# Separate per-slot source-index buffers for the second layer's gathers in a two-layer GNN kernel

A Trainium2 kernel in raw Bass, reviewed for correctness before it was run.

## The reference

~~~python
import numpy as np
import jax
import jax.numpy as jnp
def _softmax(x, axis=-1):
    return jax.nn.softmax(x, axis=axis)
def _gelu(x):
    return jax.nn.gelu(x, approximate=True)
def _silu(x):
    return jax.nn.silu(x)
def _sigmoid(x):
    return jax.nn.sigmoid(x)
def _layernorm(x, axis=-1, eps=1e-05):
    m = jnp.mean(x, axis=axis, keepdims=True)
    v = jnp.var(x, axis=axis, keepdims=True)
    return (x - m) / jnp.sqrt(v + eps)
def _scatter_add(tgt, idx, src, axis=0):
    return tgt.at[idx].add(src)
def _segment_sum(src, seg, n):
    return jax.ops.segment_sum(src, seg, n)
kernel_name = 'mk_gnn_resnorm_d2_gnn_r32_22548a'
def setup_inputs(seed: int=0):
    np.random.seed(seed)
    _w = jnp.asarray
    def _rec_inputs():
        import jax
        import jax.numpy as jnp
        _gk = jax.random.key(seed)
        x = -0.0009044 + 1 * jax.random.normal(jax.random.fold_in(_gk, 1), (3125, 32), jnp.float32)
        src = jax.random.randint(jax.random.fold_in(_gk, 2), (50000,), 0, 3125, jnp.int32)
        dst = jnp.minimum((3125 * jax.random.uniform(jax.random.fold_in(_gk, 3), (50000,)) ** 2.0).astype(jnp.int32), 99999)
        _o = jnp.argsort(dst, stable=True)
        src = src[_o]
        dst = dst[_o]
        edge_attr_16 = 0.000196303 + 1.00016 * jax.random.normal(jax.random.fold_in(_gk, 13), (50000, 16), jnp.float32)
        edge_attr_4 = 0.00109026 + 0.999989 * jax.random.normal(jax.random.fold_in(_gk, 14), (50000, 4), jnp.float32)
        edge_attr_8 = jax.random.uniform(jax.random.fold_in(_gk, 15), (50000, 8), jnp.float32, 0.0, 1)
        return (x, src, dst, edge_attr_16, edge_attr_4, edge_attr_8)
    x, src, dst, edge_attr_16, edge_attr_4, edge_attr_8 = _rec_inputs()
    def _L0_gnn_setup():
        import jax, jax.numpy as jnp
        import numpy as np
        N = 50000
        E = 50000
        D_IN = 32
        D_EF = 16
        D_H = 64
        D_MSG = 32
        D_UP = 32
        def mlp2(h, W1, b1, W2, b2):
            return jax.nn.relu(h @ W1 + b1) @ W2 + b2
        key = jax.random.key(seed)
        ks = jax.random.split(key, 10)
        s = 0.05
        return {'x': jax.random.normal(ks[0], (N, D_IN), dtype=jnp.float32), 'degrees': jax.random.uniform(ks[1], (N, 1), dtype=jnp.float32), 'edge_features': jax.random.normal(ks[2], (E, D_EF), dtype=jnp.float32), 'W1m': jax.random.normal(ks[3], (2 * D_IN + D_EF, D_H), dtype=jnp.float32) * s, 'b1m': jnp.zeros((D_H,), dtype=jnp.float32), 'W2m': jax.random.normal(ks[4], (D_H, D_MSG), dtype=jnp.float32) * s, 'b2m': jnp.zeros((D_MSG,), dtype=jnp.float32), 'W1u': jax.random.normal(ks[5], (D_IN + D_MSG, D_H), dtype=jnp.float32) * s, 'b1u': jnp.zeros((D_H,), dtype=jnp.float32), 'W2u': jax.random.normal(ks[6], (D_H, D_UP), dtype=jnp.float32) * s, 'b2u': jnp.zeros((D_UP,), dtype=jnp.float32), 'edge_index': jax.random.randint(ks[7], (2, E), 0, N, dtype=jnp.int64)}
    _L0_gnn_all = _L0_gnn_setup()
    _L0_gnn_in = {k: v for k, v in _L0_gnn_all.items() if k in ('W1m', 'b1m', 'W2m', 'b2m', 'W1u', 'b1u', 'W2u', 'b2u')}
    del _L0_gnn_all
    def _L1_gnn_setup():
        import jax, jax.numpy as jnp
        import numpy as np
        MUL = 8
        INV_SQRT3 = float(1.0 / np.sqrt(3.0))
        A_SCALAR = float(np.sqrt(1.0 / 128.0))
        A_VECTOR = float(np.sqrt(3.0 / 128.0))
        SQRT2 = float(np.sqrt(2.0))
        N_NODES, N_EDGES, NUM_BASIS, HIDDEN = (50000, 25000, 8, 256)
        WEIGHT_NUMEL = 4 * MUL * MUL
        k = jax.random.split(jax.random.key(seed), 7)
        node_features = jax.random.normal(k[0], (N_NODES, 4 * MUL), jnp.float32)
        edge_src = jax.random.randint(k[1], (N_EDGES,), 0, N_NODES)
        edge_dst = jax.random.randint(k[2], (N_EDGES,), 0, N_NODES)
        edge_sh = jax.random.normal(k[3], (N_EDGES, 4), jnp.float32)
        edge_scalars = jax.random.uniform(k[4], (N_EDGES, NUM_BASIS), jnp.float32)
        fc_w1 = jax.random.normal(k[5], (NUM_BASIS, HIDDEN), jnp.float32)
        fc_w2 = jax.random.normal(k[6], (HIDDEN, WEIGHT_NUMEL), jnp.float32)
        return dict(node_features=node_features, edge_src=edge_src, edge_dst=edge_dst, edge_sh=edge_sh, edge_scalars=edge_scalars, fc_w1=fc_w1, fc_w2=fc_w2)
    _L1_gnn_all = _L1_gnn_setup()
    _L1_gnn_in = {k: v for k, v in _L1_gnn_all.items() if k in ('fc_w1', 'fc_w2')}
    del _L1_gnn_all
    return {'x': x, 'src': src, 'dst': dst, 'edge_attr_16': edge_attr_16, 'edge_attr_4': edge_attr_4, 'edge_attr_8': edge_attr_8, 'L0_gnn_W1m': _L0_gnn_in['W1m'], 'L0_gnn_b1m': _L0_gnn_in['b1m'], 'L0_gnn_W2m': _L0_gnn_in['W2m'], 'L0_gnn_b2m': _L0_gnn_in['b2m'], 'L0_gnn_W1u': _L0_gnn_in['W1u'], 'L0_gnn_b1u': _L0_gnn_in['b1u'], 'L0_gnn_W2u': _L0_gnn_in['W2u'], 'L0_gnn_b2u': _L0_gnn_in['b2u'], 'L1_gnn_fc_w1': _L1_gnn_in['fc_w1'], 'L1_gnn_fc_w2': _L1_gnn_in['fc_w2']}
def reference(x, src, dst, edge_attr_16, edge_attr_4, edge_attr_8, L0_gnn_W1m, L0_gnn_b1m, L0_gnn_W2m, L0_gnn_b2m, L0_gnn_W1u, L0_gnn_b1u, L0_gnn_W2u, L0_gnn_b2u, L1_gnn_fc_w1, L1_gnn_fc_w2):
    import jax
    import jax.numpy as jnp
    def _L0_gnn_ref(x, degrees, edge_features, W1m, b1m, W2m, b2m, W1u, b1u, W2u, b2u, edge_index):
        import jax, jax.numpy as jnp
        import numpy as np
        N = 50000
        E = 50000
        D_IN = 32
        D_EF = 16
        D_H = 64
        D_MSG = 32
        D_UP = 32
        def mlp2(h, W1, b1, W2, b2):
            return jax.nn.relu(h @ W1 + b1) @ W2 + b2
        src = edge_index[0]
        dst = edge_index[1]
        x_i = x[dst]
        x_j = x[src]
        msg_in = jnp.concatenate([x_i, x_j, edge_features], axis=-1)
        msgs = mlp2(msg_in, W1m, b1m, W2m, b2m)
        agg = jax.ops.segment_sum(msgs, dst, num_segments=x.shape[0])
        upd_in = jnp.concatenate([x, agg], axis=-1)
        return mlp2(upd_in, W1u, b1u, W2u, b2u)
    def _L1_gnn_ref(node_features, edge_src, edge_dst, edge_sh, edge_scalars, fc_w1, fc_w2):
        import jax, jax.numpy as jnp
        import numpy as np
        MUL = 8
        INV_SQRT3 = float(1.0 / np.sqrt(3.0))
        A_SCALAR = float(np.sqrt(1.0 / 128.0))
        A_VECTOR = float(np.sqrt(3.0 / 128.0))
        SQRT2 = float(np.sqrt(2.0))
        N_NODES, N_EDGES, NUM_BASIS, HIDDEN = (50000, 25000, 8, 256)
        WEIGHT_NUMEL = 4 * MUL * MUL
        N = node_features.shape[0]
        E = edge_src.shape[0]
        h = jax.nn.relu(edge_scalars @ (fc_w1 * (1.0 / np.sqrt(NUM_BASIS)))) * SQRT2
        w = (h @ (fc_w2 * (1.0 / np.sqrt(HIDDEN)))).reshape(E, 4, MUL, MUL)
        x = node_features[edge_src]
        s1 = x[:, :MUL]
        v1 = x[:, MUL:].reshape(E, MUL, 3)
        s2 = edge_sh[:, 0]
        v2 = edge_sh[:, 1:4]
        out_s = A_SCALAR * (jnp.einsum('eu,euw->ew', s1 * s2[:, None], w[:, 0]) + INV_SQRT3 * jnp.einsum('eui,ei,euw->ew', v1, v2, w[:, 1]))
        out_v = A_VECTOR * INV_SQRT3 * (jnp.einsum('eu,euw,ei->ewi', s1, w[:, 2], v2) + jnp.einsum('eui,euw->ewi', v1 * s2[:, None, None], w[:, 3]))
        edge_features = jnp.concatenate([out_s, out_v.reshape(E, 3 * MUL)], axis=1)
        node_out = jax.ops.segment_sum(edge_features, edge_dst, num_segments=N)
        return node_out * (1.0 / np.sqrt(E / N))
    edge_index = jnp.stack([src, dst])
    deg = jnp.maximum(jax.ops.segment_sum(jnp.ones(dst.shape, jnp.float32), dst, num_segments=3125), 1.0)
    deg_isqrt = deg ** (-0.5)
    x = _layernorm(x + _L0_gnn_ref(x, deg_isqrt[:, None], edge_attr_16, L0_gnn_W1m, L0_gnn_b1m, L0_gnn_W2m, L0_gnn_b2m, L0_gnn_W1u, L0_gnn_b1u, L0_gnn_W2u, L0_gnn_b2u, edge_index), axis=-1)
    x = _layernorm(x + _L1_gnn_ref(x, src, dst, edge_attr_4, edge_attr_8, L1_gnn_fc_w1, L1_gnn_fc_w2), axis=-1)
    return x
_drawn_inputs = setup_inputs
def setup_inputs(seed=0):
    import zlib
    import numpy as np
    out = dict(_drawn_inputs(seed))
    spreads = {'L0_gnn_b1m': (0.0, 0.1),
     'L0_gnn_b2m': (0.0, 0.1),
     'L0_gnn_b1u': (0.0, 0.339),
     'L0_gnn_b2u': (0.0, 0.1)}
    factors = {'edge_attr_16': 3.157}
    for name, (base, spread) in spreads.items():
        noise = np.random.default_rng([zlib.crc32(name.encode()), seed]).standard_normal(out[name].shape)
        drawn = base * np.exp(spread * noise) if base else spread * noise
        out[name] = jnp.asarray(drawn.astype(out[name].dtype))
    for name, factor in factors.items():
        out[name] = (out[name] * factor).astype(out[name].dtype)
    return out
~~~

## The kernel before

This version failed with a data race:

~~~text
RaceCondition: Single-core race (core 0)
WRITE(src_i0) without proper synchronization with prior op READ(src_i0) that updates gathered00 to 1552, but this WRITE only waited on gathered00 >= 1536. The current op is SDMA packets on HWDGE queue of SP (qSPDynamicHW) engines 0,1,2,3,4,5,6,7,8,9,10,11,12,13,14,15 (#402 on engine 0).
Prior Instruction I-455 :  PL DMACopy out=[dt.float32@gat00_set:[[256, 128], [1, 64]]] in=[dt.float32@src_table_set:[[64, 3328], [1, 64]], dt.int32@src_i0_set:[[4, 128], [1, 1]], R[Pool_last_index_453]] queue=qPoolDynamic mode=Copy oob_is_err=True cce_op=AluOpType.bypass single_packet=False ant_dge_precooked=False  update:S[gathered00]+=16
Current Instruction I-269 :  SP DMACopy wait:S[msgs]>=R[SP_tmp_266] out=[dt.int32@src_i0_set:[[4, 128], [1, 4]]] in=[dt.int32@in_src_g_set:[[4, 128], [1, 4]]] queue=qSPDynamicHW mode=Copy oob_is_err=True cce_op=AluOpType.bypass single_packet=False ant_dge_precooked=True  update:S[src1_in0]+=16
~~~

~~~python
from contextlib import ExitStack
import numpy as np
import concourse.bass as bass
from concourse import mybir
ALU = mybir.AluOpType
ACT = mybir.ActivationFunctionType
AX_X = mybir.AxisListType.X
F32 = mybir.dt.float32
BF16 = mybir.dt.bfloat16
I32 = mybir.dt.int32
P = 128
N, D = 3125, 32
E = 50000
TILES = 4
GE = TILES * P
NG = -(-E // GE)
EP = NG * GE
DEF, DEA, DES = 16, 4, 8
WIN = P - DEF
NO_DST = 1 << 20
OFF_TABLE = 3200
NB = -(-(OFF_TABLE + WIN) // P)
NT = NB * P
HB = NB // 2
DH = 64
HID = 256
MUL = 8
NCH = -(-NT // 512)
SLOTS = 4
LEAD = 2
ROUNDS = (NG - LEAD) // SLOTS
SPLIT = 3
KS = SPLIT * SPLIT * DES
EC = EP // 16
EPS = 1e-5
HSCALE = float(np.sqrt(2.0) / (np.sqrt(DES) * np.sqrt(HID)))
OSCALE = float(1.0 / np.sqrt(E / N))
C_S = float(np.sqrt(1.0 / 128.0)) * HSCALE * OSCALE
C_V = float(np.sqrt(3.0 / 128.0) / np.sqrt(3.0)) * HSCALE * OSCALE
C_S3 = C_S / float(np.sqrt(3.0))
MAX_SWEEPS = -(-N // WIN)
assert LEAD + ROUNDS * SLOTS == NG and N <= OFF_TABLE and NB == 2 * HB
class Group:
    def __init__(self, p, i, c):
        self.p, self.i, self.c = p, i, c
        self.slot = c % SLOTS
    def back(self, n):
        return Group(self.p, self.i, self.c - n)
    @property
    def at(self):
        return self.i * SLOTS + self.c
    def count(self, more):
        return self.p * NG + self.i * SLOTS + (self.c + 1 + more)
    def filled(self, each):
        uses = len(range(self.slot, NG, SLOTS))
        return self.p * (uses * each) + self.i * each + (self.c // SLOTS + 1) * each
def sweep(eng, p, step, drain):
    for c in range(LEAD):
        step(Group(p, 0, c))
    with eng.Fori(0, ROUNDS) as i:
        for c in range(LEAD, LEAD + SLOTS):
            step(Group(p, i, c))
    drain(Group(p, 0, NG))
def gnn_program(nc, x_t, x_rows, src_g, dst_row, dst_tiles, ef_t, sh_tiles, es_t,
                W1m, b1m, W2m_t, b2m, W1u, b1u, W2u, b2u, fc_w1, fc_w2, fold_rows, out):
    with ExitStack() as ctx:
        def sb(name, shape, dt=F32):
            return ctx.enter_context(nc.sbuf_tensor(name, shape, dt))
        def sem(name):
            return ctx.enter_context(nc.semaphore(name))
        def sems(name):
            return [sem(f"{name}{s}") for s in range(SLOTS)]
        src_table = nc.dram_tensor("src_table", [NT, DH], F32).ap()
        dst_table = nc.dram_tensor("dst_table", [NT, DH], F32).ap()
        x1_table = nc.dram_tensor("x1_table", [NT, D], F32).ap()
        es_stack = nc.dram_tensor("es_stack", [KS, EP], BF16).ap()
        range_rows = nc.dram_tensor("range_rows", [NG, 2], I32).ap()
        upd_hid = sb("upd_hid", [DH + 1, NT])
        xt1 = upd_hid
        upd_in = sb("upd_in", [P, NT])
        sums1 = sb("sums1", [P, NT])
        tables = sb("tables", [P, 2, NB, DH])
        x_nm = sb("x_nm", [P, NB, D])
        y = sb("y", [P, NB, D])
        yy = sb("yy", [P, NB, D])
        total = sb("total", [P, NB])
        squares = sb("squares", [P, NB])
        eps = sb("eps", [P, 1])
        std = sb("std", [P, NB])
        rstd = sb("rstd", [P, NB])
        x1 = sb("x1", [P, NB, D])
        out_sb = sb("out_sb", [P, NB, D])
        w_tab = sb("w_tab", [D + 1, 2 * DH])
        w_msg_t = sb("w_msg_t", [D, DH + 1])
        w_upd_a = sb("w_upd_a", [D, DH])
        w_upd = sb("w_upd", [P, DH])
        b_upd = sb("b_upd", [DH, 1])
        w_out = sb("w_out", [DH + 1, D])
        w1s = sb("w1s", [KS, HID], BF16)
        w1f = sb("w1f", [DES, HID])
        w1p = [sb(f"w1p{n}", [DES, HID], BF16) for n in range(SPLIT)]
        w2 = sb("w2", [P, 2, HID])
        fold = sb("fold", [P, D])
        iota_i = sb("iota_i", [P, P], I32)
        iota = sb("iota", [P, P])
        part_i = sb("part_i", [P, 1], I32)
        part = sb("part", [P, 1])
        dst_g = sb("dst_g", [NG, GE], I32)
        dst_in = sb("dst_in", [NG, GE])
        ranges = sb("ranges", [NG, 2], I32)
        range_row = sb("range_row", [1, NG, 2], I32)
        spans = sb("spans", [1, NG])
        span = sb("span", [1, 1])
        windows = sb("windows", [1, 1])
        reached = sb("reached", [1, MAX_SWEEPS])
        sweeps = sb("sweeps", [1, 1], I32)
        range_all = sb("range_all", [P, NG, 2], I32)
        base = sb("base", [P, NG])
        base_at = sb("base_at", [1, NG], I32)
        shift = sb("shift", [P, 1])
        node_of = sb("node_of", [P, NG])
        dst_l = sb("dst_l", [P, NG, TILES], I32)
        rel = sb("rel", [P, NG, TILES])
        neg_rel = sb("neg_rel", [P, NG, TILES])
        es = sb("es", [P, EC])
        esp = [sb(f"esp{n}", [P, EC], BF16) for n in range(SPLIT)]
        sh = sb("sh", [P, NG * TILES, DEA])
        sh8 = sb("sh8", [P, NG * TILES, 2 * DEA])
        src_i = [sb(f"src_i{s}", [P, TILES], I32) for s in range(SLOTS)]
        dst_b = [sb(f"dst_b{s}", [P, GE], I32) for s in range(SLOTS)]
        hot_t = [sb(f"hot_t{s}", [P, GE]) for s in range(SLOTS)]
        hot = [sb(f"hot{s}", [P, TILES, WIN]) for s in range(SLOTS)]
        d_win = [sb(f"d_win{s}", [P, DH]) for s in range(SLOTS)]
        gat0 = [sb(f"gat0{s}", [P, TILES, DH]) for s in range(SLOTS)]
        pre = [sb(f"pre{b}", [P, TILES, DH]) for b in range(2)]
        hid = [sb(f"hid{b}", [P, TILES, DH + 1]) for b in range(2)]
        gat1 = [sb(f"gat1{s}", [P, TILES, D]) for s in range(SLOTS)]
        es_in = [sb(f"es_in{s}", [KS, GE], BF16) for s in range(SLOTS)]
        hid1 = [sb(f"hid1{b}", [P, 2, GE]) for b in range(2)]
        away = sb("away", [P, TILES, WIN])
        feat = [sb(f"feat{b}", [P, TILES, 5 * MUL]) for b in range(2)]
        vv = sb("vv", [P, TILES, 3, MUL])
        pa = sb("pa", [P, TILES, 2 * MUL * MUL])
        pv = sb("pv", [P, TILES, 4, MUL * MUL])
        msg = [sb(f"msg{b}", [P, TILES, 2 * D]) for b in range(2)]
        x1_by_i = sb("x1_by_i", [P, NB, D])
        big = [ctx.enter_context(nc.psum_tensor(f"big{n}", [P, 1024], F32)) for n in range(3)]
        small = [ctx.enter_context(nc.psum_tensor(f"small{n}", [P, 512], F32)) for n in range(2)]
        banks = [b[:, 512 * h:512 * h + 512] for b in big for h in range(2)] + [s[:, :] for s in small]
        pre_ps = [big[2][:, 0:TILES * DH], big[2][:, 512:512 + TILES * DH]]
        hid_ps = big[2]
        w_ps = [b[:, :].rearrange("p (t n) -> p t n", t=TILES) for b in big[0:2]]
        x_in, tab_w, upd_w, dst_grouped, dst_by_tile, es_loaded, mlp1_w, sh_loaded = (
            sem(n) for n in ("x_in", "tab_w", "upd_w", "dst_grouped", "dst_by_tile", "es_loaded", "mlp1_w",
                             "sh_loaded"))
        cleared, nodes_in, ef_w, iotas, table_ps, table_act, table_dve = (
            sem(n) for n in ("cleared", "nodes_in", "ef_w", "iotas", "table_ps", "table_act", "table_dve"))
        src_table_out, dst_table_out, ranges_set, ranges_out, range_row_in, range_all_in = (
            sem(n) for n in ("src_table_out", "dst_table_out", "ranges_set", "ranges_out", "range_row_in",
                             "range_all_in"))
        sweeps_set, windows_set, es_cast, es_rest, es_parts_out, w1_parts, w1_stacked = (
            sem(n) for n in ("sweeps_set", "windows_set", "es_cast", "es_rest", "es_parts_out", "w1_parts",
                             "w1_stacked"))
        dve_chain = sem("dve_chain")
        window_base, sh_scaled, hot_away, vec_feats, vec_prods, vec_sums, scaled_feats = (
            sem(n) for n in ("window_base", "sh_scaled", "hot_away", "vec_feats", "vec_prods", "vec_sums",
                             "scaled_feats"))
        shifted = sem("shifted")
        tab_zero, scal_feats, indices_seen = sem("tab_zero"), sem("scal_feats"), sem("indices_seen")
        src_in, dstb_in, pre_in, gathered0, es_landed, gathered1 = (
            sems(n) for n in ("src_in", "dstb_in", "pre_in", "gathered0", "es_landed", "gathered1"))
        src1_in = sems("src1_in")
        hot_ready, pre_mm, pre_sum, relu0, seg0, added0 = (
            sem(n) for n in ("hot_ready", "pre_mm", "pre_sum", "relu0", "seg0", "added0"))
        upd_mm, upd_w_mm, upd_w_set, upd_relu, y_mm, centred, squared, var_set, std_set, x1_set, x1_out = (
            sem(n) for n in ("upd_mm", "upd_w_mm", "upd_w_set", "upd_relu", "y_mm", "centred", "squared", "var_set", "std_set", "x1_set",
                             "x1_out"))
        hid_mm, relu1, w_mm, prods, hot1, msgs, seg1, added1 = (
            sem(n) for n in ("hid_mm", "relu1", "w_mm", "prods", "hot1", "msgs", "seg1", "added1"))
        fold_mm, out_set, out_done = (sem(n) for n in ("fold_mm", "out_set", "out_done"))
        block = ctx.enter_context(nc.Block())
        @block.sync
        def _(sp):
            sp.dma_start(dst_g[:, :], dst_row.rearrange("(g e) -> g e", g=NG)).then_inc(dst_grouped, 16)
            sp.dma_start(xt1[0:D + 1, :], x_t).then_inc(x_in, 16)
            sp.dma_start(dst_l[:, :, :].rearrange("p g t -> p (g t)"), dst_tiles).then_inc(dst_by_tile, 16)
            sp.wait_ge(ranges_set, 2)
            sp.dma_start(range_rows, ranges[:, :]).then_inc(ranges_out, 16)
            sp.wait_ge(ranges_out, 16)
            sp.dma_start(range_row[:, :, :], range_rows.rearrange("(a g) r -> a g r", a=1)).then_inc(range_row_in, 16)
            sp.dma_start(range_all[:, :, :].rearrange("p g r -> p (g r)"),
                         range_rows.rearrange("g r -> (g r)").partition_broadcast(P)).then_inc(range_all_in, 16)
            for d in d_win:
                sp.dma_start(d[WIN:P, :], W1m[2 * D:2 * D + DEF, :]).then_inc(ef_w, 16)
            sp.wait_ge(sweeps_set, 1)
            n_sweeps = sp.value_load(sweeps[0:1, 0:1], min_val=1, max_val=MAX_SWEEPS)
            def load0(g):
                sp.wait_ge(pre_sum, g.count(0))
                sp.dma_start(src_i[g.slot][:, :], src_g[bass.ds(g.at, 1), :, :].rearrange("a p t -> (a p) t")).then_inc(src_in[g.slot], 16)
                sp.dma_start(dst_b[g.slot][:, :],
                             dst_row[bass.ds(g.at * GE, GE)].partition_broadcast(P)).then_inc(dstb_in[g.slot], 16)
                sp.dma_start(hot_t[g.slot][WIN:P, :], ef_t[:, bass.ds(g.at * GE, GE)]).then_inc(pre_in[g.slot], 16)
                first = sp.value_load(base_at[0:1, bass.ds(g.at, 1)], min_val=0, max_val=OFF_TABLE)
                sp.dma_start(d_win[g.slot][0:WIN, :], dst_table[bass.ds(first, WIN), :]).then_inc(pre_in[g.slot], 16)
            sp.wait_ge(dst_table_out, 16)
            with sp.Fori(0, n_sweeps) as p:
                sp.wait_ge(windows_set, p + 1)
                sweep(sp, p, load0, lambda g: None)
            sp.wait_ge(es_parts_out, 16 * SPLIT * SPLIT)
            def load1(g):
                sp.wait_ge(msgs, g.count(0))
                sp.dma_start(src_i[g.slot][:, :], src_g[bass.ds(g.at, 1), :, :].rearrange("a p t -> (a p) t")).then_inc(src1_in[g.slot], 16)
                sp.dma_start(es_in[g.slot][:, :], es_stack[:, bass.ds(g.at * GE, GE)]).then_inc(es_landed[g.slot], 16)
            with sp.Fori(0, n_sweeps) as p:
                sweep(sp, p, load1, lambda g: None)
            sp.wait_ge(out_set, 1)
            full = N // NB
            sp.dma_start(out[0:full * NB, :].rearrange("(p b) f -> p (b f)", b=NB),
                         out_sb[0:full, :, :].rearrange("p b f -> p (b f)")).then_inc(out_done, 16)
            sp.dma_start(out[full * NB:N, :].rearrange("(a b) f -> a (b f)", a=1),
                         out_sb[full:full + 1, 0:N - full * NB, :].rearrange("p b f -> p (b f)")).then_inc(out_done, 16)
            sp.wait_ge(out_done, 32)
        @block.gpsimd
        def _(pool):
            pool.iota(iota_i[:, :], [[1, P]], base=0, channel_multiplier=0).then_inc(iotas, 1)
            pool.iota(part_i[:, :], [[0, 1]], base=0, channel_multiplier=1).then_inc(iotas, 1)
            pool.wait_ge(iotas, 2)
            for n, (rows, value) in enumerate(((w_upd[DH:P - D, :], 0.0), (upd_in[0:P - D, :], 0.0), (sums1[:, :], 0.0),
                                               (upd_hid[DH:DH + 1, :], 1.0))):
                pool.memset(rows, value).then_inc(cleared, 1)
                pool.wait_ge(cleared, n + 1)
            pool.wait_ge(sweeps_set, 1)
            n_sweeps = pool.value_load(sweeps[0:1, 0:1], min_val=1, max_val=MAX_SWEEPS)
            pool.wait_ge(src_table_out, 16)
            def gather0(g):
                pool.wait_ge(src_in[g.slot], g.filled(16))
                pool.sem_inc(indices_seen, 1)
                for t in range(TILES):
                    pool.indirect_dma_start(
                        out=gat0[g.slot][:, t, :], out_offset=None, in_=src_table,
                        in_offset=bass.IndirectOffsetOnAxis(ap=src_i[g.slot][:, t:t + 1], axis=0),
                    ).then_inc(gathered0[g.slot], 16)
            with pool.Fori(0, n_sweeps) as p:
                sweep(pool, p, gather0, lambda g: None)
            pool.wait_ge(x1_out, 16)
            def gather1(g):
                pool.wait_ge(src1_in[g.slot], g.filled(16))
                pool.sem_inc(indices_seen, 1)
                for t in range(TILES):
                    pool.indirect_dma_start(
                        out=gat1[g.slot][:, t, :], out_offset=None, in_=x1_table,
                        in_offset=bass.IndirectOffsetOnAxis(ap=src_i[g.slot][:, t:t + 1], axis=0),
                    ).then_inc(gathered1[g.slot], 16)
            with pool.Fori(0, n_sweeps) as p:
                sweep(pool, p, gather1, lambda g: None)
        @block.tensor
        def _(pe):
            pe.wait_ge(x_in, 16)
            pe.wait_ge(tab_w, 48)
            pe.wait_ge(tab_zero, 1)
            xt_by_b = xt1[0:D + 1, :].rearrange("k (p b) -> k b p", b=NB)
            for c in range(NCH):
                for b in range(4 * c, min(4 * c + 4, NB)):
                    k = b - 4 * c
                    mm = pe.matmul(banks[c][:, k * P:(k + 1) * P], xt_by_b[:, b, :], w_tab[:, :],
                                   start=True, stop=True)
                mm.then_inc(table_ps, 1)
            pe.wait_ge(upd_w, 16 * 8)
            pe.matmul(banks[7][0:DH + 1, 0:DH], w_msg_t[:, :], w_upd_a[:, :], start=True, stop=True).then_inc(upd_w_mm, 1)
            pe.wait_ge(sweeps_set, 1)
            n_sweeps = pe.value_load(sweeps[0:1, 0:1], min_val=1, max_val=MAX_SWEEPS)
            pe.wait_ge(table_act, NCH // 2)
            pe.wait_ge(table_dve, NCH - NCH // 2)
            pe.wait_ge(upd_w_set, 1)
            pe.wait_ge(ef_w, 16 * SLOTS)
            def pre_products(g):
                pe.wait_ge(pre_in[g.slot], g.filled(32))
                pe.wait_ge(hot_ready, g.count(0))
                pe.wait_ge(pre_sum, g.count(SLOTS - 2))
                for t in range(TILES):
                    mm = pe.matmul(pre_ps[g.slot % 2][:, t * DH:(t + 1) * DH], hot_t[g.slot][:, t * P:(t + 1) * P],
                                   d_win[g.slot][:, :], start=True, stop=True)
                mm.then_inc(pre_mm, 1)
            def sum0(g):
                pe.wait_ge(relu0, g.count(0))
                pe.wait_ge(added0, g.count(0))
                for t in range(TILES):
                    mm = pe.matmul(small[g.slot % 2][0:DH + 1, 0:WIN], hid[g.slot % 2][:, t, :], hot[g.slot][:, t, :],
                                   start=t == 0, stop=t == TILES - 1)
                mm.then_inc(seg0, 1)
            def step0(g):
                if g.c >= 2:
                    sum0(g.back(2))
                pre_products(g)
            def drain0(g):
                sum0(g.back(2))
                sum0(g.back(1))
            with pe.Fori(0, n_sweeps) as p:
                sweep(pe, p, step0, drain0)
            pe.wait_ge(added0, n_sweeps * NG + 2)
            pe.wait_ge(nodes_in, 32)
            pe.wait_ge(cleared, 4)
            for c in range(NCH):
                w = min(512, NT - 512 * c)
                pe.matmul(banks[c][0:DH, 0:w], w_upd[:, :], upd_in[:, 512 * c:512 * c + w],
                          start=True, stop=True).then_inc(upd_mm, 1)
            pe.wait_ge(upd_relu, NCH)
            hid_by_b = upd_hid[:, :].rearrange("k (p b) -> k b p", b=NB)
            for h in range(2):
                for b in range(HB):
                    mm = pe.matmul(small[h][:, b * D:(b + 1) * D], hid_by_b[:, h * HB + b, :], w_out[:, :],
                                   start=True, stop=True)
                mm.then_inc(y_mm, 1)
            pe.wait_ge(w1_stacked, 16 * SPLIT * SPLIT)
            pe.wait_ge(mlp1_w, 16 * 4)
            def hidden1(g):
                pe.wait_ge(es_landed[g.slot], g.filled(16))
                pe.wait_ge(relu1, g.count(0))
                for c in range(2):
                    mm = pe.matmul(hid_ps[:, c * GE:(c + 1) * GE], w1s[:, c * P:(c + 1) * P], es_in[g.slot][:, :],
                                   start=True, stop=True)
                mm.then_inc(hid_mm, 1)
            def weights1(g):
                pe.wait_ge(relu1, g.count(1))
                pe.wait_ge(prods, g.count(0))
                for t in range(TILES):
                    for c in range(2):
                        mm = pe.matmul(w_ps[g.slot % 2][:, t, :], hid1[g.slot % 2][:, c, t * P:(t + 1) * P],
                                       w2[:, c, :], start=c == 0, stop=c == 1)
                mm.then_inc(w_mm, 1)
            def sum1(g):
                pe.wait_ge(msgs, g.count(SLOTS))
                pe.wait_ge(hot1, g.count(1))
                pe.wait_ge(added1, g.count(0))
                for t in range(TILES):
                    mm = pe.matmul(small[g.slot % 2][t % 2 * 2 * D:(t % 2 + 1) * 2 * D, 0:WIN], msg[g.slot % 2][:, t, :],
                                   hot[g.slot][:, t, :], start=t < 2, stop=t >= 2)
                mm.then_inc(seg1, 1)
            def step1(g):
                hidden1(g)
                if g.c >= 1:
                    weights1(g.back(1))
                if g.c >= 2:
                    sum1(g.back(2))
            def drain1(g):
                weights1(g.back(1))
                sum1(g.back(2))
                sum1(g.back(1))
            with pe.Fori(0, n_sweeps) as p:
                sweep(pe, p, step1, drain1)
            pe.wait_ge(added1, n_sweeps * NG + 2)
            sums_by_b = sums1[:, :].rearrange("k (p b) -> k b p", b=NB)
            for h in range(2):
                for b in range(HB):
                    mm = pe.matmul(banks[h][:, b * D:(b + 1) * D], sums_by_b[:, h * HB + b, :], fold[:, :],
                                   start=True, stop=True)
                mm.then_inc(fold_mm, 1)
        @block.scalar
        def _(act):
            act.dma_start(w_tab[0:D, 0:DH], W1m[0:D, :]).then_inc(tab_w, 16)
            act.dma_start(w_tab[0:D, DH:2 * DH], W1m[D:2 * D, :]).then_inc(tab_w, 16)
            act.dma_start(w_tab[D:D + 1, 0:DH], b1m.rearrange("(a n) -> a n", a=1)).then_inc(tab_w, 16)
            act.dma_start(w_msg_t[:, 0:DH], W2m_t).then_inc(upd_w, 16)
            act.dma_start(w_msg_t[:, DH:DH + 1], b2m.rearrange("(n a) -> n a", a=1)).then_inc(upd_w, 16)
            act.dma_start(w_upd_a[:, :], W1u[D:2 * D, :]).then_inc(upd_w, 16)
            act.dma_start(b_upd[:, :], b1u.rearrange("(n a) -> n a", a=1)).then_inc(upd_w, 16)
            act.dma_start(w_out[0:DH, :], W2u).then_inc(upd_w, 16)
            act.dma_start(w_out[DH:DH + 1, :], b2u.rearrange("(a n) -> a n", a=1)).then_inc(upd_w, 16)
            act.dma_start(w_upd[P - D:P, :], W1u[0:D, :]).then_inc(upd_w, 16)
            for c in range(1, NCH, 2):
                act.wait_ge(table_ps, c + 1)
                nb = min(4, NB - 4 * c)
                act.activation(tables[:, :, 4 * c:4 * c + nb, :],
                               banks[c][:, 0:nb * P].rearrange("p (b h f) -> p h b f", h=2, f=DH),
                               ACT.Copy).then_inc(table_act, 1)
            act.wait_ge(table_act, NCH // 2)
            act.wait_ge(table_dve, NCH - NCH // 2)
            act.dma_start(src_table.rearrange("(p b) f -> p (b f)", b=NB),
                          tables[:, 1, :, :].rearrange("p b f -> p (b f)")).then_inc(src_table_out, 16)
            act.dma_start(dst_table.rearrange("(p b) f -> p (b f)", b=NB),
                          tables[:, 0, :, :].rearrange("p b f -> p (b f)")).then_inc(dst_table_out, 16)
            act.dma_start(es[:, :], es_t).then_inc(es_loaded, 16)
            act.dma_start(sh[:, :, :].rearrange("p t k -> p (t k)"), sh_tiles).then_inc(sh_loaded, 16)
            act.dma_start(upd_in[P - D:P, :], x_t[0:D, :]).then_inc(nodes_in, 16)
            act.dma_start(x_nm[:, :, :].rearrange("p b f -> p (b f)"), x_rows).then_inc(nodes_in, 16)
            act.dma_start(fold[:, :], fold_rows).then_inc(upd_w, 16)
            w2_rows = fc_w2.rearrange("(c p) n -> p c n", c=2)
            act.dma_start(w1f[:, :], fc_w1).then_inc(mlp1_w, 16)
            act.dma_start(w2[:, :, 0:64], w2_rows[:, :, 64:128]).then_inc(mlp1_w, 16)
            act.dma_start(w2[:, :, 64:128], w2_rows[:, :, 0:64]).then_inc(mlp1_w, 16)
            act.dma_start(w2[:, :, 128:256], w2_rows[:, :, 128:256]).then_inc(mlp1_w, 16)
            act.wait_ge(cleared, 4)
            act.wait_ge(upd_w_mm, 1)
            act.activation(w_upd[0:DH + 1, :], banks[7][0:DH + 1, 0:DH], ACT.Copy).then_inc(upd_w_set, 1)
            act.wait_ge(es_loaded, 16)
            for n in range(SPLIT):
                if n:
                    act.wait_ge(es_rest, n)
                act.activation(esp[n][:, :], es[:, :], ACT.Copy).then_inc(es_cast, 1)
            act.wait_ge(es_cast, SPLIT)
            for j in range(SPLIT):
                for i in range(SPLIT):
                    r = (j * SPLIT + i) * DES
                    act.dma_start(es_stack[r:r + DES, :].rearrange("f (c e) -> (f c) e", e=EC),
                                  esp[i][:, :]).then_inc(es_parts_out, 16)
            act.wait_ge(w1_parts, 3)
            for j in range(SPLIT):
                for i in range(SPLIT):
                    r = (j * SPLIT + i) * DES
                    act.dma_start(w1s[r:r + DES, :], w1p[j][:, :]).then_inc(w1_stacked, 16)
            act.wait_ge(sh_loaded, 16)
            act.activation(sh8[:, :, 0:1], sh[:, :, 0:1], ACT.Copy, scale=C_S).then_inc(sh_scaled, 1)
            act.activation(sh8[:, :, 1:DEA], sh[:, :, 1:DEA], ACT.Copy, scale=C_S3).then_inc(sh_scaled, 1)
            act.activation(sh8[:, :, DEA:2 * DEA], sh[:, :, :], ACT.Copy, scale=C_V).then_inc(sh_scaled, 1)
            act.wait_ge(sweeps_set, 1)
            n_sweeps = act.value_load(sweeps[0:1, 0:1], min_val=1, max_val=MAX_SWEEPS)
            def relu_0(g):
                act.wait_ge(pre_sum, g.count(SLOTS))
                act.wait_ge(seg0, g.count(0))
                act.activation(hid[g.slot % 2][:, :, 0:DH], pre[g.slot % 2][:, :, :], ACT.Relu).then_inc(relu0, 1)
            with act.Fori(0, n_sweeps) as p:
                sweep(act, p, relu_0, lambda g: None)
            for c in range(NCH):
                w = min(512, NT - 512 * c)
                act.wait_ge(upd_mm, c + 1)
                act.activation(upd_hid[0:DH, 512 * c:512 * c + w], banks[c][0:DH, 0:w], ACT.Relu,
                               bias=b_upd[:, :]).then_inc(upd_relu, 1)
            def norm_parts(turn):
                for h in range(2):
                    half = slice(h * HB, (h + 1) * HB)
                    act.wait_ge(centred, 2 * turn + h + 1)
                    act.activation(y[:, half, :], yy[:, half, :], ACT.Square).then_inc(squared, 1)
                for h in range(2):
                    half = slice(h * HB, (h + 1) * HB)
                    act.wait_ge(var_set, 2 * turn + h + 1)
                    act.activation(std[:, half], squares[:, half], ACT.Sqrt, scale=1.0 / D,
                                   bias=eps[:, :]).then_inc(std_set, 1)
            norm_parts(0)
            act.wait_ge(x1_set, 1)
            act.dma_start(x1_table.rearrange("(p b) f -> p (b f)", b=NB),
                          x1_by_i[:, :, :].rearrange("p b f -> p (b f)")).then_inc(x1_out, 16)
            def relu_1(g):
                act.wait_ge(hid_mm, g.count(0))
                act.wait_ge(w_mm, g.count(0))
                act.activation(hid1[g.slot % 2][:, :, :].rearrange("p c e -> p (c e)"), hid_ps[:, :],
                               ACT.Relu).then_inc(relu1, 1)
            def hot_1(g):
                act.wait_ge(seg1, g.count(0))
                act.wait_ge(hot1, g.count(0))
                for t in range(TILES):
                    last = act.activation(away[:, t, :], iota[:, 0:WIN], ACT.Square,
                                          bias=neg_rel[:, bass.ds(g.at, 1), t:t + 1].rearrange("p a b -> p (a b)"))
                last.then_inc(hot_away, 1)
                act.wait_ge(hot_away, g.count(0))
                act.activation(hot[g.slot][:, :, :], away[:, :, :], ACT.Relu, scale=-1.0, bias=1.0).then_inc(hot1, 1)
            def scale_1(g):
                act.wait_ge(gathered1[g.slot], g.filled(16 * TILES))
                act.wait_ge(prods, g.count(0))
                for t in range(TILES):
                    last = act.activation(feat[g.slot % 2][:, t, MUL:5 * MUL], gat1[g.slot][:, t, :], ACT.Copy,
                                          scale=sh8[:, bass.ds(g.at * TILES + t, 1), 0:1].rearrange("p a b -> p (a b)"))
                last.then_inc(scaled_feats, 1)
            def step1(g):
                relu_1(g)
                hot_1(g)
                scale_1(g)
            with act.Fori(0, n_sweeps) as p:
                act.wait_ge(windows_set, n_sweeps + p + 2)
                sweep(act, p, step1, lambda g: None)
            norm_parts(1)
        @block.vector
        def _(dve):
            done = [0]
            def link(ins):
                done[0] += 1
                ins.then_inc(dve_chain, 1)
                dve.wait_ge(dve_chain, done[0])
            link(dve.memset(w_tab[D:D + 1, DH:2 * DH], 0.0))
            dve.memset(shift[:, :], 0.0)
            dve.memset(eps[:, :], EPS).then_inc(tab_zero, 1)
            dve.wait_ge(dst_grouped, 16)
            dve.tensor_reduce(ranges[:, 0:1], dst_g[:, :], AX_X, ALU.min).then_inc(ranges_set, 1)
            link(dve.scalar_tensor_tensor(out=dst_in[:, :], in0=dst_g[:, :], scalar=float(NO_DST), in1=dst_g[:, :],
                                          op0=ALU.is_lt, op1=ALU.mult))
            dve.tensor_reduce(ranges[:, 1:2], dst_in[:, :], AX_X, ALU.max).then_inc(ranges_set, 1)
            dve.wait_ge(iotas, 2)
            dve.tensor_copy(iota[:, :], iota_i[:, :])
            link(dve.tensor_copy(part[:, :], part_i[:, :]))
            def evacuate(c):
                dve.wait_ge(table_ps, c + 1)
                nb = min(4, NB - 4 * c)
                dve.tensor_copy(tables[:, :, 4 * c:4 * c + nb, :],
                                banks[c][:, 0:nb * P].rearrange("p (b h f) -> p h b f", h=2, f=DH)).then_inc(table_dve, 1)
            for c in range(0, NCH, 2):
                evacuate(c)
            dve.wait_ge(range_row_in, 16)
            link(dve.tensor_tensor(spans[:, :], range_row[:, :, 1], range_row[:, :, 0], ALU.subtract))
            link(dve.tensor_reduce(span[:, :], spans[:, :], AX_X, ALU.max))
            link(dve.tensor_scalar(reached[:, :], iota[0:1, 0:MAX_SWEEPS], float(WIN), span[:, 0:1], ALU.mult, ALU.is_le))
            link(dve.tensor_reduce(windows[:, :], reached[:, :], AX_X, ALU.add))
            dve.tensor_copy(sweeps[:, :], windows[:, :]).then_inc(sweeps_set, 1)
            dve.wait_ge(range_all_in, 16)
            dve.wait_ge(dst_by_tile, 16)
            def set_windows(sweep_no):
                if not isinstance(sweep_no, int):
                    dve.wait_ge(shifted, sweep_no)
                dve.tensor_scalar(base[:, :], range_all[:, :, 0], shift[:, 0:1], None, ALU.add).then_inc(window_base, 1)
                dve.wait_ge(window_base, sweep_no + 1)
                dve.tensor_scalar(node_of[:, :], base[:, :], part[:, 0:1], None, ALU.add)
                dve.tensor_scalar(base_at[:, :], base[0:1, :], float(OFF_TABLE), None, ALU.min)
                first = base[:, :, None].to_broadcast([P, NG, TILES])
                dve.tensor_tensor(rel[:, :, :], dst_l[:, :, :], first, ALU.subtract)
                dve.tensor_tensor(neg_rel[:, :, :], first, dst_l[:, :, :], ALU.subtract).then_inc(windows_set, 1)
                dve.wait_ge(windows_set, sweep_no + 1)
                dve.tensor_scalar(shift[:, :], shift[:, :], float(WIN), None, ALU.add).then_inc(shifted, 1)
            set_windows(0)
            for s, n in ((pre_sum, SLOTS), (added0, 2), (seg0, 2), (relu1, 1), (prods, 2), (msgs, SLOTS),
                         (added1, 2), (w_mm, 2), (seg1, SLOTS), (hot1, 1)):
                dve.sem_inc(s, n)
            link(dve.memset(hid[0][:, :, :], 1.0))
            link(dve.memset(hid[1][:, :, :], 1.0))
            for n in range(SPLIT - 1):
                dve.wait_ge(es_cast, n + 1)
                dve.tensor_tensor(es[:, :], es[:, :], esp[n][:, :], ALU.subtract).then_inc(es_rest, 1)
            dve.wait_ge(mlp1_w, 16 * 4)
            for n in range(SPLIT):
                dve.tensor_copy(w1p[n][:, :], w1f[:, :]).then_inc(w1_parts, 1)
                if n < SPLIT - 1:
                    dve.wait_ge(w1_parts, n + 1)
                    link(dve.tensor_tensor(w1f[:, :], w1f[:, :], w1p[n][:, :], ALU.subtract))
            n_sweeps = dve.value_load(sweeps[0:1, 0:1], min_val=1, max_val=MAX_SWEEPS)
            def one_hots(g):
                dve.wait_ge(dstb_in[g.slot], g.filled(16))
                dve.tensor_scalar(hot_t[g.slot][0:WIN, :], dst_b[g.slot][0:WIN, :], node_of[0:WIN, bass.ds(g.at, 1)], None,
                                  ALU.is_equal)
                for t in range(TILES):
                    last = dve.tensor_scalar(hot[g.slot][:, t, :], iota[:, 0:WIN],
                                             rel[:, bass.ds(g.at, 1), t:t + 1].rearrange("p a b -> p (a b)"), None,
                                             ALU.is_equal)
                last.then_inc(hot_ready, 1)
            def sum_pre(g):
                dve.wait_ge(gathered0[g.slot], g.filled(16 * TILES))
                dve.wait_ge(pre_mm, g.count(0))
                dve.tensor_tensor(pre[g.slot % 2][:, :, :].rearrange("p t f -> p (t f)"), pre_ps[g.slot % 2],
                                  gat0[g.slot][:, :, :].rearrange("p t f -> p (t f)"), ALU.add).then_inc(pre_sum, 1)
            def add_to_nodes(g, first, acc, rows, summed, credit, added):
                dve.wait_ge(summed, g.count(credit))
                dve.wait_ge(added, g.count(1))
                there = acc[0:rows, bass.ds(first, WIN)]
                dve.tensor_tensor(there, there, small[g.slot % 2][0:rows, 0:WIN], ALU.add).then_inc(added, 1)
            def add0(g):
                first = dve.value_load(base_at[0:1, bass.ds(g.at, 1)], min_val=0, max_val=OFF_TABLE)
                add_to_nodes(g, first, upd_in, DH + 1, seg0, 2, added0)
            def step0(g):
                one_hots(g)
                if g.c >= 2:
                    add0(g.back(2))
                if g.c >= 1:
                    sum_pre(g.back(1))
            def drain0(g):
                add0(g.back(2))
                sum_pre(g.back(1))
                add0(g.back(1))
            def next0(g):
                drain0(g)
                set_windows(g.p + 1)
            with dve.Fori(0, n_sweeps) as p:
                sweep(dve, p, step0, next0)
            def layernorm(src, src_ready, res, turn, normed):
                halves = [slice(h * HB, (h + 1) * HB) for h in range(2)]
                steps = []
                for h, half in enumerate(halves):
                    dve.wait_ge(src_ready, h + 1)
                    steps.append(dve.tensor_tensor(y[:, half, :], src[h][:, 0:HB * D].rearrange("p (b f) -> p b f", f=D),
                                                   res[:, half, :], ALU.add))
                    link(steps[-1])
                    link(dve.tensor_reduce(total[:, half], y[:, half, :], AX_X, ALU.add))
                    dve.scalar_tensor_tensor(out=yy[:, half, :], in0=total[:, half, None].to_broadcast([P, HB, D]),
                                             scalar=-1.0 / D, in1=y[:, half, :], op0=ALU.mult,
                                             op1=ALU.add).then_inc(centred, 1)
                for h, half in enumerate(halves):
                    dve.wait_ge(squared, 2 * turn + h + 1)
                    dve.tensor_reduce(squares[:, half], y[:, half, :], AX_X, ALU.add).then_inc(var_set, 1)
                for h, half in enumerate(halves):
                    dve.wait_ge(std_set, 2 * turn + h + 1)
                    link(dve.reciprocal(rstd[:, half], std[:, half]))
                    last = normed(half, rstd[:, half])
                return last
            def to_x1_by_i(half, r):
                dve.tensor_tensor(x1_by_i[:, half, 0:MUL], yy[:, half, 0:MUL], r[:, :, None].to_broadcast([P, HB, MUL]),
                                  ALU.mult)
                return dve.tensor_tensor(x1_by_i[:, half, MUL:D].rearrange("p b (i u) -> p b u i", i=3),
                                         yy[:, half, MUL:D].rearrange("p b (u i) -> p b u i", i=3),
                                         r[:, :, None, None].to_broadcast([P, HB, MUL, 3]), ALU.mult)
            layernorm(small, y_mm, x_nm, 0, to_x1_by_i).then_inc(x1_set, 1)
            dve.tensor_tensor(x1[:, :, :], yy[:, :, :], rstd[:, :, None].to_broadcast([P, NB, D]), ALU.mult)
            link(dve.memset(shift[:, :], 0.0))
            set_windows(n_sweeps + 1)
            dve.wait_ge(sh_scaled, 3)
            def times_v2(g):
                dve.wait_ge(vec_sums, g.count(0))
                m = msg[g.slot % 2]
                h = sh8[:, bass.ds(g.at * TILES, TILES), DEA + 1:2 * DEA]
                dve.tensor_tensor(m[:, :, 5 * MUL:8 * MUL].rearrange("p t (i w) -> p t i w", i=3),
                                  m[:, :, None, MUL:2 * MUL].to_broadcast([P, TILES, 3, MUL]),
                                  h[:, :, :, None].to_broadcast([P, TILES, 3, MUL]), ALU.mult).then_inc(msgs, 1)
            def step1(g):
                f, m, w, rows = feat[g.slot % 2], msg[g.slot % 2], w_ps[g.slot % 2], gat1[g.slot]
                v2 = sh8[:, bass.ds(g.at * TILES, TILES), 1:DEA]
                if g.c >= 2:
                    first = dve.value_load(base_at[0:1, bass.ds(g.back(2).at, 1)], min_val=0, max_val=OFF_TABLE)
                dve.wait_ge(gathered1[g.slot], g.filled(16 * TILES))
                dve.tensor_tensor(vv[:, :, :, :], rows[:, :, MUL:D].rearrange("p t (i u) -> p t i u", i=3),
                                  v2[:, :, :, None].to_broadcast([P, TILES, 3, MUL]), ALU.mult).then_inc(vec_feats, 1)
                if g.c >= 1:
                    times_v2(g.back(1))
                dve.wait_ge(vec_feats, g.count(0))
                dve.tensor_reduce(f[:, :, 0:MUL], vv[:, :, :, :].rearrange("p t i u -> p t u i"), AX_X,
                                  ALU.add).then_inc(scal_feats, 1)
                dve.wait_ge(w_mm, g.count(2))
                dve.tensor_tensor(pv[:, :, 0, :].rearrange("p t (u w) -> p t u w", w=MUL),
                                  w[:, :, 128:192].rearrange("p t (u w) -> p t u w", w=MUL),
                                  rows[:, :, 0:MUL, None].to_broadcast([P, TILES, MUL, MUL]), ALU.mult)
                dve.wait_ge(scaled_feats, g.count(0))
                dve.tensor_tensor(pv[:, :, 1:4, :].rearrange("p t i (u w) -> p t i u w", w=MUL),
                                  w[:, :, None, 192:256].rearrange("p t i (u w) -> p t i u w", w=MUL)
                                  .to_broadcast([P, TILES, 3, MUL, MUL]),
                                  f[:, :, 2 * MUL:5 * MUL].rearrange("p t (i u) -> p t i u", i=3)[:, :, :, :, None]
                                  .to_broadcast([P, TILES, 3, MUL, MUL]), ALU.mult).then_inc(vec_prods, 1)
                dve.wait_ge(scal_feats, g.count(0))
                dve.tensor_tensor(pa[:, :, :].rearrange("p t (u w) -> p t u w", w=MUL),
                                  w[:, :, 0:128].rearrange("p t (u w) -> p t u w", w=MUL),
                                  f[:, :, 0:2 * MUL, None].to_broadcast([P, TILES, 2 * MUL, MUL]), ALU.mult).then_inc(prods, 1)
                if g.c >= 2:
                    add_to_nodes(g.back(2), first, sums1, P, seg1, SLOTS, added1)
                dve.wait_ge(vec_prods, g.count(0))
                dve.tensor_reduce(m[:, :, MUL:5 * MUL].rearrange("p t (j w) -> p t j w", w=MUL),
                                  pv[:, :, :, :].rearrange("p t j (u w) -> p t j w u", w=MUL), AX_X,
                                  ALU.add).then_inc(vec_sums, 1)
                dve.wait_ge(prods, g.count(2))
                dve.tensor_reduce(m[:, :, 0:MUL], pa[:, :, :].rearrange("p t (u w) -> p t w u", w=MUL), AX_X, ALU.add)
            def drain1(g):
                times_v2(g.back(1))
                for n in (2, 1):
                    first = dve.value_load(base_at[0:1, bass.ds(g.back(n).at, 1)], min_val=0, max_val=OFF_TABLE)
                    add_to_nodes(g.back(n), first, sums1, P, seg1, SLOTS, added1)
                set_windows(n_sweeps + g.p + 2)
            with dve.Fori(0, n_sweeps) as p:
                sweep(dve, p, step1, drain1)
            def to_out(half, r):
                return dve.tensor_tensor(out_sb[:, half, :], yy[:, half, :], r[:, :, None].to_broadcast([P, HB, D]), ALU.mult)
            layernorm(banks, fold_mm, x1, 1, to_out).then_inc(out_set, 1)
def kernel(x, src, dst, edge_attr_16, edge_attr_4, edge_attr_8, L0_gnn_W1m, L0_gnn_b1m, L0_gnn_W2m, L0_gnn_b2m,
           L0_gnn_W1u, L0_gnn_b1u, L0_gnn_W2u, L0_gnn_b2u, L1_gnn_fc_w1, L1_gnn_fc_w2):
    import concourse.bacc as bacc
    from concourse.bass_utils import run_bass_kernel_spmd
    def padded(a, rows, fill=0):
        a = np.asarray(a)
        full = np.full((rows,) + a.shape[1:], fill, a.dtype)
        full[:a.shape[0]] = a
        return full
    xp = padded(x, NT)
    dp = padded(dst, EP, NO_DST)
    fold = np.zeros((2, 2 * D, D), np.float32)
    for w in range(MUL):
        fold[:, w, w] = 1
        for i in range(3):
            fold[:, [(2 + i) * MUL + w, (5 + i) * MUL + w], MUL + 3 * w + i] = 1
    arrays = {
        "x_t": np.concatenate([xp.T, np.ones((1, NT), xp.dtype)]),
        "x_rows": xp.reshape(P, NB * D),
        "src_g": np.ascontiguousarray(padded(src, EP).reshape(NG, TILES, P).transpose(0, 2, 1)),
        "dst_row": dp,
        "dst_tiles": np.ascontiguousarray(dp.reshape(NG * TILES, P).T),
        "ef_t": np.ascontiguousarray(padded(edge_attr_16, EP).T),
        "sh_tiles": np.ascontiguousarray(padded(edge_attr_4, EP).reshape(NG * TILES, P, DEA).transpose(1, 0, 2)).reshape(P, -1),
        "es_t": np.ascontiguousarray(padded(edge_attr_8, EP).T).reshape(P, EC),
        "W1m": np.asarray(L0_gnn_W1m), "b1m": np.asarray(L0_gnn_b1m),
        "W2m_t": np.ascontiguousarray(np.asarray(L0_gnn_W2m).T), "b2m": np.asarray(L0_gnn_b2m),
        "W1u": np.asarray(L0_gnn_W1u), "b1u": np.asarray(L0_gnn_b1u),
        "W2u": np.asarray(L0_gnn_W2u), "b2u": np.asarray(L0_gnn_b2u),
        "fc_w1": np.asarray(L1_gnn_fc_w1), "fc_w2": np.asarray(L1_gnn_fc_w2),
        "fold_rows": fold.reshape(P, D),
    }
    nc = bacc.Bacc("TRN2", target_bir_lowering=False, num_devices=1)
    ins = {n: nc.dram_tensor(f"in_{n}", a.shape, mybir.dt.from_np(a.dtype), kind="ExternalInput").ap()
           for n, a in arrays.items()}
    out = nc.dram_tensor("out_x", (N, D), F32, kind="ExternalOutput").ap()
    gnn_program(nc, **ins, out=out)
    r = run_bass_kernel_spmd(nc, [{f"in_{n}": a for n, a in arrays.items()}], core_ids=[0])
    return r.results[0]["out_x"]
~~~

## The change

The kernel runs two message-passing layers over 98 groups of 512 edges, each pipelined through four slots, and the SP queue prefetches the second layer's inputs while the first layer drains. The change gives the second layer its own index tiles, `src_i1`, filled by `load1` and read by `gather1`. The early prefetch then no longer shares memory with the first layer's last gathers, and no wait is added.

~~~diff
--- before.py
+++ after.py
@@ -126,8 +126,9 @@
         esp = [sb(f"esp{n}", [P, EC], BF16) for n in range(SPLIT)]
         sh = sb("sh", [P, NG * TILES, DEA])
         sh8 = sb("sh8", [P, NG * TILES, 2 * DEA])
         src_i = [sb(f"src_i{s}", [P, TILES], I32) for s in range(SLOTS)]
+        src_i1 = [sb(f"src_i1{s}", [P, TILES], I32) for s in range(SLOTS)]
         dst_b = [sb(f"dst_b{s}", [P, GE], I32) for s in range(SLOTS)]
         hot_t = [sb(f"hot_t{s}", [P, GE]) for s in range(SLOTS)]
         hot = [sb(f"hot{s}", [P, TILES, WIN]) for s in range(SLOTS)]
         d_win = [sb(f"d_win{s}", [P, DH]) for s in range(SLOTS)]
@@ -208,9 +209,9 @@
                 sweep(sp, p, load0, lambda g: None)
             sp.wait_ge(es_parts_out, 16 * SPLIT * SPLIT)
             def load1(g):
                 sp.wait_ge(msgs, g.count(0))
-                sp.dma_start(src_i[g.slot][:, :], src_g[bass.ds(g.at, 1), :, :].rearrange("a p t -> (a p) t")).then_inc(src1_in[g.slot], 16)
+                sp.dma_start(src_i1[g.slot][:, :], src_g[bass.ds(g.at, 1), :, :].rearrange("a p t -> (a p) t")).then_inc(src1_in[g.slot], 16)
                 sp.dma_start(es_in[g.slot][:, :], es_stack[:, bass.ds(g.at * GE, GE)]).then_inc(es_landed[g.slot], 16)
             with sp.Fori(0, n_sweeps) as p:
                 sweep(sp, p, load1, lambda g: None)
             sp.wait_ge(out_set, 1)
@@ -248,9 +249,9 @@
                 pool.sem_inc(indices_seen, 1)
                 for t in range(TILES):
                     pool.indirect_dma_start(
                         out=gat1[g.slot][:, t, :], out_offset=None, in_=x1_table,
-                        in_offset=bass.IndirectOffsetOnAxis(ap=src_i[g.slot][:, t:t + 1], axis=0),
+                        in_offset=bass.IndirectOffsetOnAxis(ap=src_i1[g.slot][:, t:t + 1], axis=0),
                     ).then_inc(gathered1[g.slot], 16)
             with pool.Fori(0, n_sweeps) as p:
                 sweep(pool, p, gather1, lambda g: None)
         @block.tensor
~~~

## The check

The check is the build for the chip, then a run in the instruction-level simulator with its race detector on. The run must end, and the outputs must be finite and agree with the reference within bounds. The ways it can end:

A. it passes
B. a data race: two accesses to the same memory (SBUF, PSUM or DRAM) that nothing orders, a PSUM bank conflict among them
C. a semaphore race: a wait that different increments can meet, or an increment or clear that is not ordered with a wait and can change what the wait sees
D. deadlock or hang: instructions wait on each other for ever, whether the build finds the cycle, the simulator stops, or the run times out
E. NaN or inf turns up in an output or on the way
F. wrong values: finite, but they differ from the reference by more than the check allows
G. a read of memory that was never written or still holds another tile's data, or an access out of bounds
H. the build refuses the kernel: no space, an operand or instruction that the hardware rules do not allow, or a check of the builder such as low-precision accumulation
I. the chip stops the program with an error

## The review, before the run

**Sizes.** `NG` = 98, `ROUNDS` = 24, `NB` = 26, `NT` = 3328, `WIN` = 112. Destinations are sorted and are sparsest near node 3125, at about 8 edges per node. A group therefore spans about 64 nodes, below 112, so `n_sweeps` is 1. The old report agrees: slot 0 has 25 uses, and 24·64 + 16 = 1552 is the first gather of group 96.

**The reported race.** `msgs` starts at 4, so `load1` for groups 0..3 passes `sp.wait_ge(msgs, g.count(0))` while groups 94..97 of layer 0 are still pending. Those four calls now write only `src_i1` and `es_in`, which layer 0 never touches. `gather0` keeps `src_i`, and both users in layer 1 were moved together.

**Reuse of `src_i1`, `es_in`, `gat1`.**
- `load1(g)` with g ≥ 4 needs g+1 on `msgs`, which means real message g−4.
- That message follows DVE's wait on `gathered1[g.slot]` for 64 per use, so all four index reads are over.
- It also follows `w_mm(g-4)`, hence `hid_mm(g-4)`, so `es_in` is free.
- `scaled_feats(g-4)` precedes it too, so ACT's read of `gat1` is over before `gather1(g)` writes there.
- This is the same chain as `load0`/`gather0` through `pre_sum`, which had already run for more than 90 groups.

**Build.** Names `src_i10`..`src_i13` do not collide with `src_i0`..`src_i3`. The addition is 64 bytes per partition. The total is about 202 KB, and the Trainium skill's SBUF page gives about 208 KiB usable.

**Transition.** The early failure left this part unexercised.
- PE waits `added0` ≥ 100 before the update matmuls. That covers every `sum_pre` and `add0` read of banks 4 to 7.
- `upd_relu` ≥ 7 frees banks 0 to 6 before `y_mm`, `hid_ps` and `w_ps`.
- `x1_set`, then `x1_out`, orders `x1_table` before `gather1`.
- `set_windows(n_sweeps + 1)` raises `windows_set` to 3, and ACT waits for `n_sweeps + p + 2` = 3. `shifted` stands at 2 when 2 is asked for.
- `hot` passes from DVE to ACT only after `x1_set`, which follows the last `sum0`.

**Layer 1 credits.**
- `hid_ps`: `relu1` starts at 1, so `hidden1(g)` waits for `relu1(g-1)`.
- `hid1`: `w_mm` starts at 2, so ACT waits for `w_mm(g-2)`.
- `w_ps` and `feat`: `prods` starts at 2 and is raised by the last of the three readers, so g−2 is complete.
- `small`: `added1(g-2)` precedes `sum1(g)`.
- `msg`: DVE waits for `seg1(g-2)` inside `add_to_nodes` before its reductions write that half.
- `hot`: ACT waits for `seg1(g-4)`. `away` is protected by `hot1(g-1)` and `hot_away`.
- The single buffers `vv`, `pv` and `pa` are used only by DVE. `scal_feats`, `vec_sums` and the next `vec_feats` wait cover each rewrite.

**Progress.** DVE's step g needs `w_mm(g)`, which PE issues in step g+1 after `sum1(g-2)` and `hidden1(g+1)`. Those need `msgs(g-2)`, `added1(g-4)`, `relu1(g)` and `load1(g+1)`, and the last needs `msgs(g-3)`. All come from earlier DVE steps or from ACT work that does not wait on DVE's step g. There is no cycle, and the drain finishes groups 96 and 97.

**PSUM.** `sum1` interleaves two accumulations in one bank, on partitions 0–63 and 64–127. The skill's PSUM page makes the start flag's clearing region per bank and 32-partition quadrant, so they are independent. In `w_ps`, each tile finishes both chunks before the next starts.

**Values.** The `w2` column swap matches `feat`: the dot product meets block 1 and s1·s2 meets block 0. `C_V` equals `C_S` numerically, so one scale serves all of `scale_1`. `fold` maps rows 16+8i+w and 40+8i+w to column 8+3w+i and drops the intermediate rows 8..15. Padded edges have zero one-hots. Windows end below 3328. The output rows split as 3120 + 5.

**Least trusted place.** The long second-layer pipeline in DVE and ACT `step1` deserves the least trust. The failure shown stopped before it ran, and its ordering rests on transitive chains. Each chain examined closes.

A 86%, B 6%, C 2%, D 2%, E 0.5%, F 2%, G 0.5%, H 0.5%, I 0.5%

Forecast: A

## The result

The version passed the check.

## Why

**The old race.** `load0` ends after `sp.wait_ge(pre_sum, g.count(0))` has asked for 98. `pre_sum` starts at 4, so 94 real sums suffice, and groups 94 to 97 may still be pending.

`load1` then waits on `msgs`, which also starts at 4, so its first four calls pass at once. Slot 0 had seen 24 uses × 64 = 1536 through group 92. The first gather of group 96 raises it to 1552. These are the two numbers in the report, and they also show that layer 0 ran one sweep.

**The first four loads now.** `load1` writes `src_i1` and `es_in`, and no layer-0 code names either. `src_i` is never rewritten after layer 0, so the read at 1552 has no later writer. Its read of `es_stack` is ordered by `sp.wait_ge(es_parts_out, 16 * SPLIT * SPLIT)`, which is 144, the total of nine DMAs.

**Reuse inside layer 1.** `load1(g)` for g ≥ 4 asks for g+1 on `msgs`, hence the real message of group g−4. `times_v2` raises `msgs` once per group: 97 times in the steps and once in the drain.

DVE reaches that message only after `dve.wait_ge(gathered1[g.slot], g.filled(16 * TILES))`. All four index reads of that slot are therefore over. The `w_mm` and `scaled_feats` waits of the same DVE step cover PE's read of `es_in` and ACT's read of `gat1`.

**Handover of the other shared buffers.**
- `hot` passes from DVE to ACT behind `act.wait_ge(x1_set, 1)`, which follows `y_mm` and so the last `sum0`.
- Banks 0 to 6 are free after `pe.wait_ge(upd_relu, NCH)`.
- `small` still holds the update output that DVE reads in `layernorm`. The `added1` credit of 2 would let `sum1` pass for groups 0 and 1. `pe.wait_ge(msgs, g.count(SLOTS))` holds it, because a real message comes after that layernorm in DVE's stream. The `hot1` wait holds it too, because ACT's own increments of `hot1` come after `act.wait_ge(x1_set, 1)`.

**Small slips, none of them run.**
- Moving only `load1` to `src_i1` would leave `gather1` reading the last layer-0 indices: finite, wrong values.
- Moving only `gather1` would read index tiles that nothing ever wrote.
- Seeding `msgs` with 5 would let `load1` for group 4 overwrite `src_i10` while group 0's gathers may still read it.

**What decides.** The two versions differ only in this buffer. One raced on `src_i0` and the other passed, so the separation removes that race. The earlier report stopped at its first fault, on a layer-1 load, and says nothing about the rest of layer 1. The pass is the only run shown that covers layer 1.

**Not settled.** The pass does not say by which chain the detector accepted each reuse. More than one sweep was not run, so every term multiplied by `p` stayed at zero. The error margin and the run time are not shown.

## On a chip

No chip run is shown. The message columns 0 to 7 come from a DVE reduction with no increment of its own, and PE relies on `msgs`, raised by a later DVE instruction; the Trainium skill's ScalarE/VectorE queue description (PSUM page) calls that queue strict FIFO, but no measurement shown covers this use. The accuracy of `ACT.Sqrt` on the chip is also left open; nothing shown states it for this kernel's values.

## The review in hindsight

The forecast was right. The deciding step was to split `load1` in two. The calls for groups 0 to 3 pass on credit and write only buffers that layer 0 never uses. Later calls are held by the message of group g−4, which comes after DVE's `gathered1` wait. Checking 24·64 + 16 = 1552 against the report tied the count to the run that failed.

One reason given was incomplete. "`small`: `added1(g-2)` precedes `sum1(g)`" does not hold for groups 0 and 1, where the `added1` credit of 2 passes the wait. The two waits above it, `pe.wait_ge(msgs, g.count(SLOTS))` and `pe.wait_ge(hot1, g.count(1))`, each keep `sum1` behind DVE's layernorm reads of `small` there: each needs an increment made after those reads. The conclusion stands, but that first use was not closed by the line named.

## What to carry to other kernels

When a semaphore is seeded with credits, check the first uses apart from the steady state: those whose count the credits already meet pass without waiting for anything real. List every buffer they write and look for readers left over from the phase before. If a buffer is split to remove such an overlap, move its writer and its reader together, then recount the reuse inside the new phase. A race report that stopped early says nothing about the phases after it.
